# A change to a kernel

A Trainium2 kernel in Tile for eight cores. Each change is traced through the code before it is run; then its result is given, and at the end why.

## The inputs

From the reference program:

~~~python
kernel_name = 'mk_adj_resnorm_d2_adj_r2_54c998'
~~~

The reference program's inputs, by name, type and shape, before any split over the cores:

~~~text
x: bfloat16 [8, 2048, 128]
adj: bfloat16 [8, 2048, 2048]
L0_gnn_W: bfloat16 [128, 128]
L0_gnn_a: bfloat16 [128, 1]
L0_gnn_ln_g: bfloat16 [128]
L0_gnn_ln_b: bfloat16 [128]
L0_gnn_W1: bfloat16 [128, 128]
L0_gnn_b1: bfloat16 [128]
L0_gnn_W2: bfloat16 [128, 128]
L0_gnn_b2: bfloat16 [128]
L0_gnn_W3: bfloat16 [128, 128]
L0_gnn_b3: bfloat16 [128]
L1_gnn_W_proj: bfloat16 [128, 128]
L1_gnn_a_w: bfloat16 [1, 65]
L1_gnn_bias: bfloat16 [128]
~~~

## The kernel

This version passes the check below.

~~~python
import concourse.bass as bass
from concourse import mybir
from concourse.bass import MemoryType
from concourse.masks import make_identity
BF = mybir.dt.bfloat16
F32 = mybir.dt.float32
A = mybir.AluOpType
AF = mybir.ActivationFunctionType
AX = mybir.AxisListType
N = 2048
F = 128
NT = 16
H = 4
CT = 8
EPS = 1e-5
def input_shard_spec():
    b = ("core_a", "core_b", "hbm")
    return {"x": (b, None, None), "adj": (b, None, None)}
def kernel(tc, ins, outs):
    nc = tc.nc
    V, S, G, T = nc.vector, nc.scalar, nc.gpsimd, nc.tensor
    x = ins["x"][0]
    adj = ins["adj"][0]
    out = outs[0]
    nc.scalar.preload_act_table_set("natural_log_exp_and_others")
    import contextlib
    from collections import deque
    ET = mybir.EngineType
    with contextlib.ExitStack() as st:
        const = st.enter_context(tc.tile_pool(name="const", bufs=1))
        zp = st.enter_context(tc.tile_pool(name="zp", bufs=1, space=MemoryType.PSUM))
        ap_ = st.enter_context(tc.tile_pool(name="ap", bufs=1, space=MemoryType.PSUM))
        strm = st.enter_context(tc.tile_pool(name="strm", bufs=2))
        pc0 = st.enter_context(tc.tile_pool(name="pc0", bufs=1))
        wk = st.enter_context(tc.tile_pool(name="wk", bufs=1))
        dram = st.enter_context(tc.tile_pool(name="dram", bufs=1, space=MemoryType.DRAM))
        l0cm = tc.tile_pool(name="l0", bufs=1)
        l0 = l0cm.__enter__()
        def zt(k, shape, dt):
            return zp.tile(shape, dt, name=f"z{k}", tag=f"z{k}")
        def acct(shape, dt):
            return ap_.tile(shape, dt, name="acc", tag="acc")
        ms = tc.manual_schedule(engines={ET.PE, ET.Activation, ET.DVE, ET.Pool, ET.SP})
        st.enter_context(ms)
        def load(name, ap, shape, pool=const, eng=nc.scalar):
            t = pool.tile(shape, BF, name=name)
            eng.dma_start(out=t[:], in_=ap)
            return t
        aw = ins["L1_gnn_a_w"]
        xs = l0.tile([128, NT, F], BF, name="xs")
        blk = l0.tile([128, NT, 64], BF, name="blk")
        xsrc = x.rearrange("(t p) f -> p t f", p=128)
        nc.sync.dma_start(out=xs[:, 0:8], in_=xsrc[:, 0:8])
        W_ = load("W_", ins["L0_gnn_W"][:, :], [128, 128], l0)
        a_ = load("a_", ins["L0_gnn_a"][:, :], [128, 1], l0)
        weh = load("weh", aw[0, 64:65].partition_broadcast(128), [128, 1], l0)
        for hf in range(2):
            src = bass.AP(adj.tensor, adj.offset + hf * (64 * N + 64), [[N, 64], [128 * N + 128, NT], [1, 64]])
            nc.sync.dma_start(out=blk[64 * hf:64 * hf + 64], in_=src)
        nc.sync.dma_start(out=xs[:, 8:16], in_=xsrc[:, 8:16])
        ads = {}
        def adload(i):
            ads[i] = strm.tile([128, N], BF, name="ad", tag="ad", bufs=2)
            nc.sync.dma_start(out=ads[i][:], in_=adj[i * 128:(i + 1) * 128, :])
        adload(0)
        W1 = load("W1", ins["L0_gnn_W1"][:, :], [128, 128], l0)
        W2 = load("W2", ins["L0_gnn_W2"][:, :], [128, 128], l0)
        W3 = load("W3", ins["L0_gnn_W3"][:, :], [128, 128], l0)
        adload(1)
        idt = const.tile([128, 128], BF, name="idt")
        make_identity(nc, idt[:])
        Wp = load("Wp", ins["L1_gnn_W_proj"][:, :], [128, 128], l0, nc.gpsimd)
        wlr = l0.tile([128, 2], BF, name="wlr")
        for k in range(2):
            nc.gpsimd.dma_start(out=wlr[:, k:k + 1], in_=bass.AP(aw[0, 0:64].tensor, aw[0, 0:64].offset + 32 * k, [[0, 4], [1, 32], [1, 1]]))
        b1h = load("b1h", ins["L0_gnn_b1"][:].unsqueeze(1), [128, 1], l0, nc.gpsimd)
        b2h = load("b2h", ins["L0_gnn_b2"][:].unsqueeze(1), [128, 1], l0, nc.gpsimd)
        b3r = load("b3r", ins["L0_gnn_b3"][:].unsqueeze(0), [1, 128], l0, nc.gpsimd)
        lnb = load("lnb", ins["L0_gnn_ln_b"][:].partition_broadcast(128), [128, 128], l0, nc.gpsimd)
        lng = load("lng", ins["L0_gnn_ln_g"][:].partition_broadcast(128), [128, 128], l0, nc.gpsimd)
        bia = load("bia", ins["L1_gnn_bias"][:].partition_broadcast(128), [128, 128], const, nc.gpsimd)
        LR = l0.tile([128, 8], BF, name="LR")
        V.memset(LR[:], 0.0)
        ones1 = const.tile([1, 128], BF, name="ones1")
        V.memset(ones1[:], 1.0)
        zero = const.tile([128, 264], BF, name="zero")
        V.memset(zero[:], 0.0)
        epsc = const.tile([128, 1], F32, name="epsc")
        V.memset(epsc[:], EPS)
        w08 = const.tile([128, 1], F32, name="w08")
        w02 = const.tile([128, 1], F32, name="w02")
        wpen = const.tile([128, 1], F32, name="wpen")
        HT = 8
        Pbs = [l0.tile([128, HT, 128], BF, name=f"Pb{k}") for k in range(2)]
        V.memset(Pbs[0][:], 0.0)
        V.memset(Pbs[1][:], 0.0)
        warm = zt(0, [128, 1024], F32)
        for k in range(24):
            T.matmul(warm[:, (k % 2) * 512:(k % 2) * 512 + 264], zero[:, 0:128], zero[:], start=True, stop=True)
        x1 = const.tile([128, NT, F], BF, name="x1")
        g = const.tile([128, NT, H, 33], BF, name="g")
        g2 = const.tile([128, NT, H, 33], BF, name="g2")
        cc = const.tile([128, NT, H], F32, name="cc")
        ncc = const.tile([128, NT, H], F32, name="ncc")
        el = const.tile([128, NT, H], BF, name="el")
        U = [pc0.tile([128, N], BF, name=f"U{i}") for i in range(CT)]
        AT = [None, None]
        AT[0] = pc0.tile([128, NT, 1024], BF, name="AT0")
        def prep_u(i, k):
            q = slice(k * 1024, k * 1024 + 1024)
            S.activation(U[i][:, q], ads[i][:, q], AF.Exp, scale=w08[:, 0:1])
        adm = {}
        def prep_m(i):
            pen = strm.tile([128, N], BF, name="pen", tag="pen", bufs=2)
            V.tensor_scalar(pen[:], ads[i][:], 1e-5, wpen[:, 0:1], A.is_le, A.mult)
            nc.gpsimd.dma_start(out=pen[:], in_=adj[i * 128:(i + 1) * 128, :], accum_op=A.add)
            adm[i] = pen
        pts = {}
        def prep_t(i, k):
            pts[i] = zt(k, [128, NT, 128], BF)
            for j in range(NT):
                T.transpose(pts[i][:, j, :], adm[i][:, j * 128:(j + 1) * 128], idt[:])
        def prep_x(i, k):
            c, t = divmod(i, CT)
            q = slice(k * 8, k * 8 + 8)
            S.activation(AT[c][:, q, t * 128:(t + 1) * 128], pts[i][:, q, :], AF.Exp, scale=w02[:, 0:1])
        def rstd_of(mv, nt, pool, nm):
            lnv = pool.tile([128, nt], F32, name=nm + "l", tag=nm + "l")
            S.activation(lnv[:], mv[:, :, 1], AF.Ln, bias=epsc[:, 0:1])
            r = pool.tile([128, nt], F32, name=nm + "r", tag=nm + "r")
            S.activation(r[:], lnv[:], AF.Exp, scale=-0.5)
            return r
        b1 = const.tile([128, 1], F32, name="b1")
        b2 = const.tile([128, 1], F32, name="b2")
        WT = l0.tile([128, 128], BF, name="WT")
        WpT = l0.tile([128, 128], BF, name="WpT")
        sm = l0.tile([128, 16], BF, name="sm")
        xb = l0.tile([128, NT, F], BF, name="xb")
        def setup_a():
            V.tensor_scalar(w08[:], weh[:], 0.8, None, A.mult)
            V.tensor_scalar(w02[:], weh[:], 0.2, None, A.mult)
            V.tensor_scalar(wpen[:], weh[:], -1e36, None, A.mult)
            wT_ps = zt(2, [128, 128], BF)
            T.transpose(wT_ps[:], W_[:], idt[:])
            V.tensor_copy(WT[:], wT_ps[:])
            sm_ps = zt(2, [128, 16], F32)
            T.matmul(sm_ps[:, 0:1], WT[:], a_[:], start=True, stop=True)
            V.tensor_copy(sm[:, 0:1], sm_ps[:, 0:1])
        def setup_b():
            V.tensor_copy(b1[:], b1h[:])
            V.tensor_copy(b2[:], b2h[:])
            for h in range(H):
                q = slice(32 * h, 32 * h + 32)
                V.tensor_copy(LR[q, h:h + 5:4], wlr[q, :])
            wpT_ps = acct([128, 128], BF)
            T.transpose(wpT_ps[:], Wp[:], idt[:])
            V.tensor_copy(WpT[:], wpT_ps[:])
            sm_ps = acct([128, 16], F32)
            T.matmul(sm_ps[:, 1:9], Wp[:], LR[:], start=True, stop=True)
            V.tensor_copy(sm[:, 1:9], sm_ps[:, 1:9])
        def l0_half(hv):
            t0 = hv * HT
            ts = slice(t0, t0 + HT)
            def lt(shape, dt, nm):
                return l0.tile(shape, dt, name=f"{nm}_{hv}")
            xT_ps = zt(hv, [128, HT, 128], BF)
            for t in range(HT):
                T.transpose(xT_ps[:, t, :], xs[:, t0 + t, :], idt[:])
            xT = lt([128, HT, 128], BF, "xT")
            V.tensor_copy(xT[:], xT_ps[:])
            yield
            e_ps = acct([128, 1024], F32)
            for t in range(HT):
                T.matmul(e_ps[:, t:t + 1], xT[:, t, :], sm[:, 0:1], start=True, stop=True)
            e = lt([128, HT], F32, "e")
            e0 = lt([128, HT], F32, "e0")
            V.tensor_copy(e0[:], e_ps[:, 0:HT])
            V.scalar_tensor_tensor(e[:], e0[:], 0.2, e0[:], A.mult, A.max)
            wh_ps = zt(hv, [128, HT, 128], F32)
            for t in range(HT):
                T.matmul(wh_ps[:, t, :], xT[:, t, :], W_[:], start=True, stop=True)
            Wh = lt([128, HT, 128], BF, "Wh")
            S.activation(Wh[:], wh_ps[:], AF.Copy)
            yield
            lg = lt([128, HT, 64], F32, "lg")
            V.tensor_tensor(lg[:], blk[:, ts, :], e[:].unsqueeze(2).to_broadcast([128, HT, 64]), A.mult)
            mx = lt([128, HT], F32, "mx")
            V.tensor_reduce(mx[:], lg[:], AX.X, A.max)
            V.tensor_tensor(lg[:], lg[:], mx[:].unsqueeze(2).to_broadcast([128, HT, 64]), A.subtract)
            pe = lt([128, HT, 64], BF, "pe")
            S.activation(pe[:], lg[:], AF.Exp)
            yield
            sme = lt([128, HT], F32, "sme")
            V.tensor_reduce(sme[:], pe[:], AX.X, A.add)
            rs = lt([128, HT], F32, "rs")
            V.reciprocal(rs[:], sme[:])
            Pb = Pbs[hv]
            for hf in range(2):
                q = slice(64 * hf, 64 * hf + 64)
                V.tensor_tensor(Pb[q, :, q], pe[q], rs[q].unsqueeze(2).to_broadcast([64, HT, 64]), A.mult)
            PT_ps = zt(hv, [128, HT, 128], BF)
            for t in range(HT):
                T.transpose(PT_ps[:, t, :], Pb[:, t, :], idt[:])
            yield
            PT = lt([128, HT, 128], BF, "PT")
            V.tensor_copy(PT[:], PT_ps[:])
            oT_ps = zt(hv, [128, HT, 128], F32)
            for t in range(HT):
                T.matmul(oT_ps[:, t, :], Wh[:, t, :], PT[:, t, :], start=True, stop=True)
            oT = lt([128, 1024], BF, "oT")
            S.activation(oT[:], oT_ps[:].rearrange("p a b -> p (a b)"), AF.Copy)
            yield
            prev = oT
            for nm, W, b in (("y1", W1, b1), ("y2", W2, b2)):
                yp = zt(hv, [128, 1024], F32)
                for k in range(2):
                    T.matmul(yp[:, k * 512:(k + 1) * 512], W[:], prev[:, k * 512:(k + 1) * 512], start=True, stop=True)
                y = lt([128, 1024], BF, nm)
                S.activation(y[:], yp[:], AF.Identity, bias=b[:, 0:1])
                yield
                y01 = l0.tile([128, 1024], BF, name="y01", tag="y01", bufs=2)
                V.tensor_scalar(y01[:], y[:], 0.01, None, A.mult)
                V.tensor_tensor(y[:], y[:], y01[:], A.max)
                prev = y
            zz = zt(hv, [128, HT, 128], F32)
            for t in range(HT):
                T.matmul(zz[:, t, :], PT[:, t, :], Wh[:, t, :], start=True, stop=False)
                T.matmul(zz[:, t, :], ones1[:], b3r[:], start=False, stop=False)
                T.matmul(zz[:, t, :], prev[:, t * 128:(t + 1) * 128], W3[:], start=False, stop=True)
            yield
            st6 = lt([128, HT, 6], F32, "st6")
            mv = lt([128, HT, 2], F32, "mv")
            for t in range(HT):
                V.bn_stats(st6[:, t, :], zz[:, t, :])
            for t in range(HT):
                V.bn_aggr(mv[:, t, :], st6[:, t, :])
            r = rstd_of(mv, HT, l0, f"ra{hv}")
            yield
            zn = lt([128, HT, 128], BF, "zn")
            V.tensor_tensor(zn[:], zz[:], mv[:, :, 0].unsqueeze(2).to_broadcast([128, HT, 128]), A.subtract)
            V.tensor_tensor(zn[:], zn[:], r[:].unsqueeze(2).to_broadcast([128, HT, 128]), A.mult)
            V.tensor_tensor(zn[:], zn[:], lng[:].unsqueeze(1).to_broadcast([128, HT, 128]), A.mult)
            V.tensor_tensor(zn[:], zn[:], xb[:, ts, :], A.add)
            yield
            st6 = lt([128, HT, 6], F32, "st6b")
            mv = lt([128, HT, 2], F32, "mvb")
            for t in range(HT):
                V.bn_stats(st6[:, t, :], zn[:, t, :])
            for t in range(HT):
                V.bn_aggr(mv[:, t, :], st6[:, t, :])
            r = rstd_of(mv, HT, l0, f"rb{hv}")
            yield
            V.tensor_tensor(zn[:], zn[:], mv[:, :, 0].unsqueeze(2).to_broadcast([128, HT, 128]), A.subtract)
            V.tensor_tensor(x1[:, ts, :], zn[:], r[:].unsqueeze(2).to_broadcast([128, HT, 128]), A.mult)
            xT_ps = zt(hv, [128, HT, 128], BF)
            for t in range(HT):
                T.transpose(xT_ps[:, t, :], x1[:, t0 + t, :], idt[:])
            yield
            x1T = lt([128, HT, 128], BF, "x1T")
            V.tensor_copy(x1T[:], xT_ps[:])
            s_ps = acct([128, 1024], F32)
            for t in range(HT):
                T.matmul(s_ps[:, t * 8:t * 8 + 8], x1T[:, t, :], sm[:, 1:9], start=True, stop=True)
            sv = s_ps[:, 0:HT * 8].rearrange("p (t k) -> p t k", k=8)
            h_ps = zt(hv, [128, HT, H, 32], F32)
            for t in range(HT):
                T.matmul(h_ps[:, t].rearrange("p h d -> p (h d)"), x1T[:, t, :], WpT[:], start=True, stop=True)
            S.activation(el[:, ts, :], sv[:, :, 0:4], AF.Exp, scale=0.8)
            es = lt([128, HT, H], F32, "es")
            S.activation(es[:], sv[:, :, 4:8], AF.Exp)
            S.activation(cc[:, ts, :], sv[:, :, 4:8], AF.Exp, scale=-0.8)
            es2 = lt([128, HT, H], F32, "es2")
            S.activation(es2[:], sv[:, :, 4:8], AF.Exp, scale=0.2)
            yield
            if hv == 0:
                mkD(0, 0)
            V.tensor_scalar(ncc[:, ts, :], cc[:, ts, :], -1.0, None, A.mult)
            V.tensor_copy(g[:, ts, :, 32], es[:])
            V.tensor_copy(g2[:, ts, :, 32], es2[:])
            V.tensor_tensor(g[:, ts, :, 0:32], h_ps[:], es[:].unsqueeze(3).to_broadcast([128, HT, H, 32]), A.mult)
            V.tensor_tensor(g2[:, ts, :, 0:32], h_ps[:], es2[:].unsqueeze(3).to_broadcast([128, HT, H, 32]), A.mult)
        Ds = {}
        def mkD(c, pr, part=None):
            if part is None:
                part = range(CT)
            if (c, pr) not in Ds:
                Ds[c, pr] = wk.tile([128, CT, 2, 128], BF, name="D", tag="D", bufs=2)
            for t in part:
                pass
            V.tensor_tensor(Ds[c, pr][:], idt[:].unsqueeze(1).unsqueeze(1).to_broadcast([128, CT, 2, 128]),
                            el[:, c * CT:c * CT + CT, pr * 2:pr * 2 + 2].unsqueeze(3).to_broadcast([128, CT, 2, 128]), A.mult)
        gens = [l0_half(0), l0_half(1)]
        def L(hv):
            return lambda: next(gens[hv], None)
        def XB():
            G.tensor_tensor(xb[:], xs[:], lnb[:].unsqueeze(1).to_broadcast([128, NT, F]), A.add)
        pieces = deque()
        for i in range(CT):
            pieces.extend([("u", i, 0), ("u", i, 1), ("x", i, 0), ("x", i, 1)])
        def pp(cnt):
            def f():
                for _ in range(cnt):
                    if not pieces:
                        return
                    k, i, q = pieces.popleft()
                    if k == "u":
                        if q == 0:
                            prep_m(i)
                        else:
                            prep_t(i, 2)
                        prep_u(i, q)
                        if q == 1 and i + 2 < CT:
                            adload(i + 2)
                    else:
                        prep_x(i, q)
            return f
        a, b = L(0), L(1)
        P1, P2, P3 = pp(1), pp(2), pp(3)
        for f in (setup_a, a, P1, a, b, P1, setup_b, a, b, P1, XB, a, b, P1, a, b, P1, a, b, P1, a, b, P2, a, b,
                  P3, a, b, P3, a, b, P3, a, b, P3, a, b, P3, a, P3, b, a, P3, b, P3, a, b, b, b, b, pp(32)):
            f()
        for gn in gens:
            assert next(gn, "x") == "x"
        l0cm.__exit__(None, None, None)
        pc1 = st.enter_context(tc.tile_pool(name="pc1", bufs=1))
        U += [pc1.tile([128, N], BF, name=f"U{i}") for i in range(CT, NT)]
        AT[1] = pc1.tile([128, NT, 1024], BF, name="AT1")
        SEQ = [list("DPDA" * 4 + "PADPDA" + "PADPDA" + "DPDA"), list("DPDAPA" * 4 + "DPDA" + "DPDA")]
        def stage_units(c, pr):
            us, js, open_ = [], iter(range(NT)), {}
            for k in SEQ[c]:
                cl = "D" if k == "D" else "R"
                if cl in open_:
                    us.append((c, pr, open_.pop(cl), 1, k, cl))
                else:
                    open_[cl] = next(js)
                    us.append((c, pr, open_[cl], 0, k, cl))
            assert not open_ and len(us) == 32
            return us
        LAG = {"D": 2, "A": 3, "P": 5}
        rot = [0]
        side = deque()
        ags = {}
        def epi_steps(c):
            ag = ags[c]
            xc = x1[:, c * CT:(c + 1) * CT, :]
            y = wk.tile([128, CT, F], BF, name="y", tag="y", bufs=1)
            st6 = wk.tile([128, CT, 6], F32, name="fst", tag="fst")
            mv = wk.tile([128, CT, 2], F32, name="fmv", tag="fmv")
            V.tensor_tensor(y[:], ag[:], xc, A.add)
            yield
            V.tensor_tensor(y[:], y[:], bia[:].unsqueeze(1).to_broadcast([128, CT, F]), A.add)
            yield
            V.tensor_scalar(ag[:], y[:], 0.5, None, A.mult)
            V.tensor_tensor(y[:], y[:], ag[:], A.max)
            yield
            V.tensor_tensor(y[:], y[:], xc, A.add)
            yield
            for t in range(CT):
                V.bn_stats(st6[:, t, :], y[:, t, :])
                V.bn_aggr(mv[:, t, :], st6[:, t, :])
                if t % 2:
                    yield
            r = rstd_of(mv, CT, wk, "rf")
            yield
            o = wk.tile([128, CT, F], BF, name="o", tag="o", bufs=1)
            for t in range(CT):
                V.tensor_scalar(o[:, t, :], y[:, t, :], mv[:, t, 0:1], r[:, t:t + 1], A.subtract, A.mult)
                if t % 4 == 3:
                    yield
            sd = dram.tile([128, CT * F], BF, name=f"sd{c}")
            nc.sync.dma_start(out=sd[:], in_=o[:].rearrange("p t f -> p (t f)"))
            rv = dram.tile([8, 128, CT * F], BF, name=f"rv{c}")
            with tc.collective(replica_groups=[list(range(8))], shared_outs=[rv[:]], sems=1) as cl:
                (recv,) = cl.sems
                inc = cl.remote_dma_broadcast_einops(rv[:], sd[:], remote_sem=recv, repeat="R p f -> S R p f")
                cl.wait_inc(recv, inc, acquire=[rv[:]])
            for r8 in range(8):
                nc.sync.dma_start(
                    out=out[r8, c * 1024:(c + 1) * 1024, :].rearrange("(t p) f -> p t f", p=128),
                    in_=rv[r8].rearrange("p (t f) -> p t f", t=CT))
        def gen_side(gn):
            def f():
                if next(gn, "x") != "x":
                    side.appendleft(f)
            return f
        accs = {}
        def evac(stg):
            c, pr = stg
            acc = accs[stg]
            if pr == 0:
                ags[c] = wk.tile([128, CT, F], BF, name="ag", tag="ag", bufs=1)
            ag = ags[c]
            for b in range(2):
                av = acc[:, b, 0:264].rearrange("p (t h d) -> p t h d", t=4, h=2)
                rd = wk.tile([128, 4, 2], F32, name="rd", tag="rd", bufs=2)
                V.reciprocal(rd[:], av[:, :, :, 32])
                V.tensor_tensor(ag[:, b * 4:b * 4 + 4, pr * 64:pr * 64 + 64].rearrange("p t (h d) -> p t h d", h=2),
                                av[:, :, :, 0:32], rd[:].unsqueeze(3).to_broadcast([128, 4, 2, 32]), A.mult)
            if pr == 1:
                side.append(gen_side(epi_steps(c)))
        def agg(u):
            c, pr, j, hh, kd, E, kj = u
            stg = (c, pr)
            h = pr * 2 + hh
            if stg not in accs:
                accs[stg] = acct([128, 2, 512], F32)
                for b in range(2):
                    T.matmul(accs[stg][:, b, 0:264], zero[:, 0:128], zero[:], start=True, stop=False)
            acc = accs[stg]
            at = AT[c][:, j, :]
            if hh == 0 and kj != "D":
                for t in range(CT):
                    o = (t % 4) * 66
                    T.matmul(acc[:, t // 4, o:o + 66], at[:, t * 128:(t + 1) * 128],
                             g2[:, j, pr * 2:pr * 2 + 2, :].rearrange("p h d -> p (h d)"),
                             start=False, stop=False, skip_group_check=True)
            for t in range(CT):
                o = (t % 4) * 66 + hh * 33
                T.matmul(acc[:, t // 4, o:o + 33], E[:, t * 128:(t + 1) * 128], g[:, j, h, :],
                         start=False, stop=False, skip_group_check=True)
        def closestage(stg):
            for b in range(2):
                T.matmul(accs[stg][:, b, 0:264], zero[:, 0:128], zero[:], start=False, stop=True)
            evac(stg)
        units = []
        for c in range(2):
            for pr in range(2):
                units += stage_units(c, pr)
        total = len(units)
        left = {}
        for u in units:
            left[u[0:2]] = left.get(u[0:2], 0) + 1
        pend = []
        order = [(c, pr) for c in range(2) for pr in range(2)]
        cur = 0
        hold = -1
        laterTT = []
        prepq = deque()
        for i in range(CT, NT):
            prepq.extend([("u", i, 0), ("u", i, 1), ("x", i, 0)])
        n = 0
        adload(CT)
        adload(CT + 1)
        while n < total or pend or side or cur < 4:
            if n < total:
                c, pr, j, hh, kd, kj = units[n]
                h = pr * 2 + hh
                if (c, pr) not in Ds:
                    mkD(c, pr)
                z = zt(rot[0] % 3, [128, 1024], F32)
                rot[0] += 1
                for t in range(CT):
                    T.matmul(z[:, t * 128:(t + 1) * 128], U[c * CT + t][:, j * 128:(j + 1) * 128],
                             Ds[c, pr][:, t, hh, :], start=True, stop=True)
                E = wk.tile([128, 1024], BF, name="E", tag="E", bufs=7)
                at = AT[c][:, j, :]
                if kd == "D":
                    V.scalar_tensor_tensor(E[:], z[:], cc[:, j, h:h + 1], at, A.max, A.mult)
                else:
                    R = wk.tile([128, 1024], BF, name="R", tag="R", bufs=4)
                    S.activation(R[:], z[:], AF.Relu, bias=ncc[:, j, h:h + 1])
                    if kd == "P":
                        G.tensor_tensor(E[:], R[:], at, A.mult)
                    else:
                        laterTT.append((n + 1, E, R, at))
                pend.append((n + LAG[kd], (c, pr, j, hh, kd, E, kj)))
                while c == 0 and prepq and (25 - len(prepq)) * 5 <= (n - 2) * 2:
                    k, i, q = prepq.popleft()
                    if k == "u":
                        if q == 0:
                            prep_m(i)
                        prep_u(i, q)
                        if q == 1 and i + 2 < NT:
                            adload(i + 2)
                    else:
                        prep_t(i, rot[0] % 3)
                        rot[0] += 1
                        prep_x(i, 0)
                        prep_x(i, 1)
                if c == 0 and n == 30:
                    mkD(0, 1)
                if c == 0 and n == 60:
                    mkD(1, 0)
            for e in [e for e in laterTT if e[0] <= n]:
                V.tensor_tensor(e[1][:], e[2][:], e[3], A.mult)
                laterTT.remove(e)
            if side:
                side.popleft()()
            if n >= hold and cur < 4:
                due = [p for p in pend if p[0] <= n and p[1][0:2] == order[cur]]
                due.sort(key=lambda p: p[0])
                for p in due:
                    agg(p[1])
                    pend.remove(p)
                    left[order[cur]] -= 1
                if left[order[cur]] == 0:
                    closestage(order[cur])
                    cur += 1
                    hold = n + 2
            n += 1
~~~

## The check

Each version is built for the chip and then run in the instruction-level simulator with its race detector on. The run must end, and the outputs must be finite and agree with the reference within bounds. A version can fail by a data race, a semaphore race, a deadlock, NaN or inf, wrong values, a read of memory that it has not written, or a refusal by the build. The simulator fills memory that was never written with NaN and refuses most reads of bytes that still belong to an earlier tile. Tile gives a tile its slot at its first write; tiles of one tag take their slots in the order in which the code first writes them, while other ready work may be reordered; a deadlock over slots is found when the kernel is built. The race detector takes semaphore waits and drains, with what follows from them, as order. Queue order serves between TensorE's matmuls and transposes, except in the row-tile case below; on another engine it does not order a compute instruction's write after an earlier compute instruction's read, whatever the distance. It also counts as data races, when nothing orders them, two engines on one PSUM bank and 32-partition quadrant, reads included; two matmuls from different row tiles of one tiling mode into one bank and quadrant; and two Pool instructions in which different Q7 cores both read or both write the same 16 partitions, the cores being counted from each operand's start partition. A wait on an engine's compute instruction covers its earlier compute instructions. Most reads of SBUF or PSUM bytes last written under another tensor's name are refused, padding included.

## Change 1, to the kernel above

~~~diff
--- before.py
+++ after.py
@@ -40,8 +40,6 @@
             return zp.tile(shape, dt, name=f"z{k}", tag=f"z{k}")
         def acct(shape, dt):
             return ap_.tile(shape, dt, name="acc", tag="acc")
-        ms = tc.manual_schedule(engines={ET.PE, ET.Activation, ET.DVE, ET.Pool, ET.SP})
-        st.enter_context(ms)
         def load(name, ap, shape, pool=const, eng=nc.scalar):
             t = pool.tile(shape, BF, name=name)
             eng.dma_start(out=t[:], in_=ap)
@@ -250,8 +248,8 @@
                 V.bn_aggr(mv[:, t, :], st6[:, t, :])
             r = rstd_of(mv, HT, l0, f"rb{hv}")
             yield
-            V.tensor_tensor(zn[:], zn[:], mv[:, :, 0].unsqueeze(2).to_broadcast([128, HT, 128]), A.subtract)
-            V.tensor_tensor(x1[:, ts, :], zn[:], r[:].unsqueeze(2).to_broadcast([128, HT, 128]), A.mult)
+            for t in range(HT):
+                V.tensor_scalar(x1[:, t0 + t, :], zn[:, t, :], mv[:, t, 0:1], r[:, t:t + 1], A.subtract, A.mult)
             xT_ps = zt(hv, [128, HT, 128], BF)
             for t in range(HT):
                 T.transpose(xT_ps[:, t, :], x1[:, t0 + t, :], idt[:])
@@ -294,33 +292,22 @@
             return lambda: next(gens[hv], None)
         def XB():
             G.tensor_tensor(xb[:], xs[:], lnb[:].unsqueeze(1).to_broadcast([128, NT, F]), A.add)
-        pieces = deque()
+        setup_a()
+        for _ in gens[0]:
+            pass
+        setup_b()
+        XB()
+        for _ in gens[1]:
+            pass
         for i in range(CT):
-            pieces.extend([("u", i, 0), ("u", i, 1), ("x", i, 0), ("x", i, 1)])
-        def pp(cnt):
-            def f():
-                for _ in range(cnt):
-                    if not pieces:
-                        return
-                    k, i, q = pieces.popleft()
-                    if k == "u":
-                        if q == 0:
-                            prep_m(i)
-                        else:
-                            prep_t(i, 2)
-                        prep_u(i, q)
-                        if q == 1 and i + 2 < CT:
-                            adload(i + 2)
-                    else:
-                        prep_x(i, q)
-            return f
-        a, b = L(0), L(1)
-        P1, P2, P3 = pp(1), pp(2), pp(3)
-        for f in (setup_a, a, P1, a, b, P1, setup_b, a, b, P1, XB, a, b, P1, a, b, P1, a, b, P1, a, b, P2, a, b,
-                  P3, a, b, P3, a, b, P3, a, b, P3, a, b, P3, a, P3, b, a, P3, b, P3, a, b, b, b, b, pp(32)):
-            f()
-        for gn in gens:
-            assert next(gn, "x") == "x"
+            prep_m(i)
+            prep_u(i, 0)
+            prep_u(i, 1)
+            if i + 2 < CT:
+                adload(i + 2)
+            prep_t(i, 2)
+            prep_x(i, 0)
+            prep_x(i, 1)
         l0cm.__exit__(None, None, None)
         pc1 = st.enter_context(tc.tile_pool(name="pc1", bufs=1))
         U += [pc1.tile([128, N], BF, name=f"U{i}") for i in range(CT, NT)]
@@ -440,6 +427,7 @@
         for i in range(CT, NT):
             prepq.extend([("u", i, 0), ("u", i, 1), ("x", i, 0)])
         n = 0
+        st.enter_context(tc.manual_schedule(engines={ET.PE, ET.Activation, ET.DVE, ET.Pool, ET.SP}))
         adload(CT)
         adload(CT + 1)
         while n < total or pend or side or cur < 4:
~~~

### Trace

1. The diff, hunk by hunk.
 - Hunk 1 removes the early `tc.manual_schedule(...)`, so the prologue and layer 0 are ordered by the scheduler.
 - Hunk 2 replaces two broadcast `tensor_tensor` instructions per half by eight `V.tensor_scalar` with scalars `mv[:, t, 0:1]` and `r[:, t:t + 1]`. It touches `zn`, `x1`, `mvb` and `rb{hv}r`.
 - Hunk 3 drops `pieces`, `pp` and the interleaved call list. The new order is `setup_a()`, all of `gens[0]`, `setup_b()`, `XB()`, all of `gens[1]`, then the eight prep rounds. It touches tags `z0`, `z1`, `z2`, `acc`, `ad`, `pen`, and the tiles `b1`, `b2`, `LR`, `WpT`, `sm`, `xb`.
 - Hunk 4 enters `manual_schedule` just before `adload(CT)`.

2. Hunk 1 and hunk 4. Does the scheduler's freedom break a data order? Dependencies are tracked from tile accesses in the order in which the code makes them, and free reordering keeps those edges. The later entry goes onto the same `st` stack, after `pc1`, and so is left before the pools close. Nothing in the removed lines writes a buffer. How the builder treats a schedule that is manual only from the middle is not in the printed lines.

3. Hunk 2, operands. `mv` is `[128, 8, 2]` F32, so `mv[:, t, 0:1]` is `[128, 1]` F32. `r` is `[128, 8]` F32, so `r[:, t:t + 1]` is `[128, 1]` F32. Two pointer scalars of one dtype are legal on the Vector engine. Trips: t=0 writes `x1[:, t0, :]`, t=4 writes `x1[:, t0+4, :]`, t=7 writes `x1[:, t0+7, :]`; with `t0 = 0` and 8 this covers tiles 0 to 15. The value is `(zn - mean) * rstd`, the same function as before with one fewer bf16 rounding in `zn`. `zn` is only read now, and nothing reads it later. `mv` here is the tile named `mvb_{hv}`, rebound before the `bn_aggr` loop, and `r` comes from `rstd_of(mv, HT, l0, f"rb{hv}")`. The form is also that of `epi_steps`. This hunk closes.

4. Hunk 3, what exists when `gens[0]` runs. `setup_a()` writes `w08`, `w02`, `wpen`, `WT` and `sm[:, 0:1]`. It does not write `b1`, `b2`, `WpT`, `LR`'s heads or `sm[:, 1:9]`. Those writes sit in `setup_b`: `V.tensor_copy(b1[:], b1h[:])`, `V.tensor_copy(b2[:], b2h[:])`, `V.tensor_copy(WpT[:], wpT_ps[:])`, `V.tensor_copy(sm[:, 1:9], sm_ps[:, 1:9])`. The only write of `xb` is `G.tensor_tensor(xb[:], xs[:], ...)` in `XB`.

5. The old order for comparison: `setup_a, a, P1, a, b, P1, setup_b, a, b, P1, XB, ...`. Half 0 had made two steps before `setup_b` and three before `XB`. The new loop `for _ in gens[0]: pass` makes every step of half 0 before either.

6. Half 0 by hand. Segment 1 writes `xT_ps` and `xT`, reading `xs` and `idt`, both written. Segment 2 reads `sm[:, 0:1]` and `W_`, both written. Segment 3 reads `blk` and `e`. Segment 4 fills `Pb` from `pe` and `rs`, on top of the memset. Segment 5 writes `PT` and `oT`. Segment 6 opens the loop with `nm="y1"`, `W=W1`, `b=b1`: two matmuls fill `yp` in `z0`, then `S.activation(y[:], yp[:], AF.Identity, bias=b[:, 0:1])`.

7. Who writes `b1` before that activation? `b1 = const.tile([128, 1], F32, name="b1")` is only the declaration. No memset names it; the memsets cover `LR`, `ones1`, `zero`, `epsc` and `Pbs`. The only writer is `setup_b`, issued after `gens[0]` is exhausted. Can the scheduler repair this by moving the copy up? It tracks access history in code order, so the activation is an earlier reader and the copy a later writer: a write-after-read edge that holds the copy behind the read. The freedom gained in hunk 1 therefore does not help. The tile has not even received a slot, since a slot comes with the first write. This is a read of memory never written.

8. The same question for the next trip, `b=b2`: again only `setup_b` writes it, so `y2` repeats the fault. Further on, `V.tensor_tensor(zn[:], zn[:], xb[:, ts, :], A.add)` with `ts = 0:8` reads `xb` before `XB()`. Later `T.matmul(s_ps..., sm[:, 1:9])` reads eight columns of a tile of which only column 0 is written, and `T.matmul(h_ps..., WpT[:])` reads an unwritten `WpT`. Five distinct early reads, all in half 0. Half 1 runs after both calls and is sound on its own.

9. `mkD(0, 0)` inside half 0: `Ds` and `mkD` are bound before the generators are driven, and `el[:, 0:8, 0:2]` was written by the activation of the segment before. This closes, apart from the contents inherited from step 8.

10. Slots in the new order. `acc` has one slot: `e_ps` of half 0 is consumed by `e0`, `s_ps` by the four activations, then `wpT_ps` and `sm_ps` in `setup_b` by their copies, then half 1. Each user's reads are issued before the next user's first write, so no cycle forms. `z2` is used in `setup_a` and then once per prep round: `prep_t(i, 2)` writes, and `prep_x(i, 0)` and `prep_x(i, 1)` read before round i+1 writes.

11. The prep rounds. i=0: `prep_m(0)`, both `prep_u`, `adload(2)`, `prep_t`, `prep_x`. The tile `ads[0]` has had its last read before the third `ad` tile is first written in two slots. i=5: `adload(7)` follows the reads of `ads[5]`. i=7: 9 is not below 8, so no load. `pen` has two slots and its readers, the transposes of round i, precede `prep_m(i + 2)`. Exponents land in `AT[0][:, q, t * 128:(t + 1) * 128]` for t=0 to 7, full coverage. This closes.

12. PSUM space is unchanged: `z0` to `z2` take two banks each and `acc` two, eight in all.

13. Weighing. The scalar rewrite, the schedule move and the prep rounds hold. The reordering of `setup_b` and `XB` behind `gens[0]` does not: the bias `b1` is read first, on every schedule, before anything writes it, followed by `b2`, `xb`, `sm[:, 1:9]` and `WpT`. The NaN fill could carry on into the outputs, but the unwritten read comes earlier in the chain, whether it is caught while building or while simulating. The forecast is a failure by reading memory never written, met first at the `y1` activation of half 0.

Verdict before the run: it reads memory that it has not written, or goes out of bounds (chance of passing: 2 in 100).

### Result

The version read memory that it had not written, or went out of bounds.

~~~text
concourse.bass_interp.WorkerFailure: Worker process crashed during simulation: 1 (exit code 1), 2 (exit code 1), 3 (exit code 1), 4 (exit code 1), 5 (exit code 1), 6 (exit code 1), 7 (exit code 1), 8 (exit code 1)
Worker 1 raised RuntimeError: Attempt to read data for sbuf tensor b1_217 (id: 49) accessed memory that's uninitialized
(The other workers' errors are in this exception's `raised`, and on stderr.)
~~~

## Trying a fix

Step 7 found this fault: worker 1's `b1_217` (id 49) is `b1`, read by the `y1` activation of half 0 before `setup_b()` writes it. The repair moves `setup_b()` and `XB()` ahead of `gens[0]`, which also supplies the later reads named in step 8.

~~~diff
--- before.py
+++ after.py
@@ -294,8 +294,8 @@
             G.tensor_tensor(xb[:], xs[:], lnb[:].unsqueeze(1).to_broadcast([128, NT, F]), A.add)
         setup_a()
+        setup_b()
+        XB()
         for _ in gens[0]:
             pass
-        setup_b()
-        XB()
         for _ in gens[1]:
             pass
~~~

Every input of `setup_b()` and `XB()` is loaded or set before the generators start, so all five early reads gain a writer. The `acc` tag then goes through `wpT_ps`, `sm_ps` and the two halves in turn, with no new tile and no cycle. What remains is the unseen effect of a schedule that turns manual midway, where an ordering fault could have been hidden. That is the smaller weight. Chance of passing: 80 in 100.

The patched version passed the check.

The run confirms that with `setup_b()` and `XB()` ahead of `gens[0]` the kernel passes the check; the patched version was not run on a chip. The patch cures the fault, because the real values are written before half 0 reads them. It gives up only the change's placing of the two calls between the halves. The two moves were tested together, so neither is proven alone. By the code, the two calls could also stand between the early steps of half 0, as in the original call list, but the loop over `gens[0]` would then have to be split; this was not run.

## Why change 1 failed

The check's rule decides the case: an activation's read of a bias never written stops the run. Tile keeps the dependencies of code order, so the scheduler does not lift the copy over the earlier read. Before the change, the call list placed `setup_b` after two steps of half 0 and `XB` after three, ahead of the sixth. A chip would be harmed too: by the code, half 0 would use leftover SBUF bytes as bias, projection weights and residual (not run).

The trace in hindsight. The forecast was right. Step 7 decided it, and step 6 had placed the read in the sixth segment. One remark in step 7, "The tile has not even received a slot", holds at most for the place of the read in code order, since the first write stands later in `setup_b`. The message comes from the simulation, so by then the build had given the tile bytes; they were uninitialized.

That also settles step 13's doubt "whether it is caught while building or while simulating": it was simulating. The four further early reads of step 8, `b2`, `xb`, `sm[:, 1:9]` and `WpT`, are in the failing code but were not reported; the patched version has none of them. Step 2 left the mid-kernel start of `manual_schedule` open, and the patched version keeps it and passes.

To carry over. When interleaved generator steps are flattened into whole loops, list each tile that a helper between the steps writes, and check that the helper still stands before the first segment that reads it; Tile keeps the code's order between a read and a later write of the same bytes, though it may reorder independent work, and will not move the write ahead.
